# A change to a kernel

A Trainium2 kernel in raw Bass. Each change is traced through the code before it is run; then its result is given, and at the end why.

## The inputs

From the reference program:

~~~python
kernel_name = 'mk_xattn_ffn_d1_seqx_r8_371e19'
~~~

The reference program's inputs, by name, type and shape:

~~~text
x: float32 [32, 64, 128]
ctx_1024: float32 [32, 64, 128]
L0_xattn_Wq: float32 [128, 128]
L0_xattn_bq: float32 [128]
L0_xattn_Wk: float32 [128, 128]
L0_xattn_bk: float32 [128]
L0_xattn_Wv: float32 [128, 128]
L0_xattn_bv: float32 [128]
L0_ffn_gate_w: float32 [128, 8]
L0_ffn_gate_b: float32 [8]
L0_ffn_w1: float32 [8, 128, 1024]
L0_ffn_b1: float32 [8, 1024]
L0_ffn_w2: float32 [8, 512, 128]
L0_ffn_b2: float32 [8, 128]
~~~

## The kernel

This version passes the check below. Parts that the changes do not touch are left out, as marked.

~~~python
from contextlib import ExitStack
import numpy as np
import concourse.bass as bass
from concourse import mybir
F32 = mybir.dt.float32
BF16 = mybir.dt.bfloat16
I32 = mybir.dt.int32
ALU = mybir.AluOpType
ACT = mybir.ActivationFunctionType
AX = mybir.AxisListType.X
P = 128
BATCH, SEQ, D = 32, 64, 128
TOK = BATCH * SEQ
NT = TOK // P
G = NT // 2
SLOTS = SEQ // 2
E = 8
FF = 512
FC = FF // P
CH = 2
XT = 256
MAX_TILES = (CH * TOK - E) // XT + E
HALVES = XT // P
AHEAD = 3
NCOL = HALVES * (MAX_TILES + AHEAD)
QUAD = D // 4
# ... lines 27 to 40 stand in the diff
           (0, 1, 0): (0, 1), (0, 1, 1): (2, 1), (1, 1, 0): (2, -1), (1, 1, 1): (0, 1)}
def constants():
    sig = lambda v: 1.0 / (1.0 + np.exp(-v))
    decay, base = 0.1, 0.5
    dop, ser, nor = ((1 - decay) * base + decay * sig(v) for v in (0.7, 0.8, 0.6))
    mem_scale = 0.4 * dop + 0.3 * ser + 0.3 * nor
    c = np.zeros((P, NCONST), np.float64)
    def put(name, v):
        c[:, COL[name][0]:COL[name][1]] = np.asarray(v, np.float64).reshape(P, -1)
    s, k = np.arange(SEQ), np.arange(SLOTS)
    ang = 2 * np.pi * np.outer(s, k) / SEQ
    fwd = np.zeros((P, 2, 2, SLOTS))
    for b in range(2):
        fwd[b * SEQ:(b + 1) * SEQ, 0, b] = np.cos(ang)
        fwd[b * SEQ:(b + 1) * SEQ, 1, b] = -np.sin(ang)
    put("fwd", np.stack([fwd, fwd * mem_scale], 1))
# ... lines 57 to 63 stand in the diff
    turn = weight[:, None] * np.exp(2j * np.pi * np.outer(k, s) / SEQ) / SEQ / 2
    inv = np.zeros((P, 2, 3, P))
    for b in range(4):
        rows, tile, cols = slice(b * SLOTS, (b + 1) * SLOTS), b // 2, slice((b % 2) * SEQ, (b % 2 + 1) * SEQ)
        inv[rows, tile, 0, cols] = turn.real
        inv[rows, tile, 1, cols] = -turn.imag
        inv[rows, tile, 2, cols] = turn.imag
    put("inv", inv)
    lam = np.arange(SEQ) / SEQ
    alpha = float(np.clip(1.0 * (1.0 + 0.5 * (1.5 - 2.0) / 2.0), 0.1, 3.0))
    beta = 2 * 1 + 1 - 2 * 1.5
    wave = np.sin(alpha * lam) * np.cos(-2.0 * lam + beta * lam ** 2)
    put("wave", np.tile(1.0 + 0.1 * wave, 2))
# ... lines 77 to 79 left out
    put("iota", np.tile(np.arange(P), (P, 1)))
    put("pcol", np.arange(P))
    put("choice", np.tile(1 + np.arange(CH * NT), (P, 1)))
    put("rev", np.tile(E - np.arange(E), (P, 1)))
    put("steps", np.tile(XT * np.arange(E), (P, 1)))
    reset = np.ones((P, E, NT))
# ... lines 86 to 88 left out
    put("dc", np.tile(SEQ * (np.arange(P) % SLOTS == 0), (P, 1)))
    put("pick", np.eye(P)[:, :3])
    nyq = np.zeros((BATCH, NT, P))
# ... lines 92 to 94 left out
class Steps:
    def __init__(self, eng, sem):
        self.eng, self.sem, self.n, self.base = eng, sem, 0, 0
    def done(self, ins):
        ins.then_inc(self.sem, 1)
        self.n += 1
    def settle(self):
        self.eng.wait_ge(self.sem, self.base + self.n)
    def enter(self, at, per_body):
        self.start, self.per_body = self.n, per_body
        self.base, self.n = self.start + at * per_body, 0
    def leave(self, times):
        assert self.n == self.per_body, (self.n, self.per_body)
        self.base, self.n = 0, self.start + times * self.per_body
def build(nc, x, ctx_in, wq, bq, wk, bk, wv, bv, gate_w, gate_b, w1, b1, w2, b2, cst, nyq, out, mem_scale):
    xn_dram = nc.dram_tensor("xn_rows", [TOK, D], F32, kind="Internal").ap()
    y_rows = CH * TOK + P * NCOL
    y_dram = nc.dram_tensor("y_rows", [y_rows, D], F32, kind="Internal").ap()
    tiles = lambda ap: ap.rearrange("(t p) d -> p t d", p=P)
    x_t, ctx_t, out_t, xn_t = tiles(x), tiles(ctx_in), tiles(out), tiles(xn_dram)
    with ExitStack() as ctx:
        def sb(name, shape, dt=F32):
            return ctx.enter_context(nc.sbuf_tensor(name, shape, dt))
        def sem(name):
            return ctx.enter_context(nc.semaphore(name))
        const = sb("const", [P, NCONST])
        nyq_inv = sb("nyq_inv", [BATCH, NT * P])
        xq = sb("xq", [P, CH, NT, D])
        x_sb, q_sb = xq[:, 0], xq[:, 1]
        ctx_sb = sb("ctx_sb", [P, NT, D])
        x1_sb = sb("x1_sb", [P, NT, D])
        w_raw = sb("w_raw", [P, 3, D])
        basis = sb("basis", [P, 3, 2, 2 * D])
        bias3 = sb("bias3", [3, 3, D])
        bsplit = sb("bsplit", [3, 4, 3 * D])
        bhalf = sb("bhalf", [3, 3, 3 * D], BF16)
        bbasis = sb("bbasis", [3, 3, 2 * D], BF16)
        dc3 = sb("dc3", [3, P], BF16)
        gw_sb = sb("gw_sb", [P, E])
        gb_sb = sb("gb_sb", [P, 1, E])
        w1_sb = sb("w1_sb", [P, E, 2 * FF])
        w2_sb = sb("w2_sb", [P, E * FC, D])
        b1_rows = sb("b1_rows", [E * 2 * FC, P])
        b2_sb = sb("b2_sb", [P, E, D])
# ... lines 139 to 147 stand in the diff
        prod1 = sb("prod1", [P, 4, 256])
        half1 = sb("half1", [P, 4, 128])
        prod2 = sb("prod2", [P, 4, 256])
        half2 = sb("half2", [P, 4, 128])
# ... lines 152 to 158 stand in the diff
        mat2_n = sb("mat2_n", [BATCH, 2, 2, 64])
        sums_n = sb("sums_n", [BATCH, 14 * QUAD])
        logit = sb("logit", [P, NT, E])
        logit2 = sb("logit2", [P, NT, E])
        rt = sb("rt", [P, 6, NT, E])
        hot = sb("hot", [P, CH, NT, E])
        chosen = sb("chosen", [P, E, NT])
        ranks = sb("ranks", [P, E, NT])
        slot_e = sb("slot_e", [P, E, NT])
# ... lines 168 to 170 left out
        tri_b = sb("tri_b", [P, P], BF16)
        ones_b = sb("ones_b", [P, P], BF16)
# ... lines 173 to 182 left out
        taken = sb("taken", [1, 1])
# ... lines 184 to 187 left out
        silu = sb("silu", [P, FC, XT])
        act = sb("act", [P, FC, XT])
        y_sb = sb("y_sb", [P, 2, HALVES, D])
        x_now = sb("x_now", [P, HALVES, D])
        y_in = xq
        xnT = res = ctx_sb
        bank = ctx.enter_context(nc.psum_tensor("bank", [P, 8, 512], F32))
        def C(name, rows=P):
            return const[0:rows, COL[name][0]:COL[name][1]]
        def sums_from(m2, s):
            n0 = m2[:, 0].rearrange("p q (c d) -> p q c d", d=QUAD)
            n1 = m2[:, 1].rearrange("p q (c d) -> p q c d", d=QUAD)
# ... lines 200 to 214 stand in the diff
                             "half2_ready", "sums_ready", "att_done", "x1_ready"))
        var2_ready, sd2_ready, scale2_ready, xn_ready, xn_out, xn_turned, xnT_ready, gate_done = (
            sem(n) for n in ("var2_ready", "sd2_ready", "scale2_ready", "xn_ready", "xn_out", "xn_turned",
                             "xnT_ready", "gate_done"))
        gap_ready, gap_exp, rowsum_ready, counted, bounds_ready, hots_ready, listed, rows_ready = (
            sem(n) for n in ("gap_ready", "gap_exp", "rowsum_ready", "counted", "bounds_ready", "hots_ready",
                             "listed", "rows_ready"))
        gathered = [[sem(f"gathered{par}{h}") for h in range(HALVES)] for par in range(2)]
        scattered = [[sem(f"scattered{par}{h}") for h in range(HALVES)] for par in range(2)]
        x_moved, xT_turned, xT_ready, up_done, silu_ready, act_ready, down_done, y_ready = (
            sem(n) for n in ("x_moved", "xT_turned", "xT_ready", "up_done", "silu_ready", "act_ready", "down_done", "y_ready"))
        gather_list, scatter_list = sem("gather_list"), sem("scatter_list")
        y_in_s = [sem(f"y_in{c}") for c in range(4)]
        res_ready, out_done = sem("res_ready"), sem("out_done")
# ... lines 229 to 238 stand in the diff
                sp.wait_ge(xn_ready, 4 * (c + 1))
                sp.dma_start(xn_t[:, 4 * c:4 * c + 4, :], q_sb[:, 4 * c:4 * c + 4, :]).then_inc(xn_out, 16)
            sp.wait_ge(bounds_ready, 1)
            last = sp.value_load(bounds[0:1, 2 * E - 1:2 * E], min_val=E, max_val=MAX_TILES)
            for h in range(HALVES):
                sp.wait_ge(scattered[0][h], ((last + 1) // 2) * 16 + 16)
                sp.wait_ge(scattered[1][h], (last // 2) * 16 + 32)
            sp.wait_ge(xn_out, 64)
            y_back = y_dram[0:CH * TOK].rearrange("(c t p) d -> p c t d", p=P, c=CH)
            for c in range(4):
                for j in range(CH):
                    sp.dma_start(y_in[:, j, 4 * c:4 * c + 4, :], y_back[:, j, 4 * c:4 * c + 4, :]).then_inc(y_in_s[c], 16)
            for c in range(4):
                sp.wait_ge(res_ready, 4 * (c + 1))
                sp.dma_start(out_t[:, 4 * c:4 * c + 4, :], res[:, 4 * c:4 * c + 4, :]).then_inc(out_done, 16)
# ... lines 254 to 260 stand in the diff
            a.dma_start(b2_sb[:].rearrange("p e d -> p (e d)"),
# ... lines 262 to 280 stand in the diff
                                     ACT.Copy).then_inc(spec_ready, 1)
# ... lines 282 to 293 stand in the diff
            keep_q(G - 2, 0)
            keep_q(G - 1, 1)
            for n, part in enumerate((range(0, NT - 4), range(NT - 4, NT))):
                at = slice(part[0], part[-1] + 1)
                a.wait_ge(var2_ready, n + 1)
                nc.scalar.activation(tok[:, 3, at], tok[:, 2, at], ACT.Sqrt).then_inc(sd2_ready, 1)
                a.wait_ge(scale2_ready, n + 1)
                for t in part:
                    nc.scalar.activation(q_sb[:, t, :], x1_sb[:, t, :], ACT.Identity,
                                         bias=tok[:, 10, t:t + 1], scale=tok[:, 4, t:t + 1]).then_inc(xn_ready, 1)
            a.wait_ge(gap_ready, 1)
            nc.scalar.activation(tok[:, 13, :], tok[:, 12, :], ACT.Exp).then_inc(gap_exp, 1)
            a.wait_ge(bounds_ready, 1)
            a.wait_ge(b1_ready, 1)
            with a.Fori(0, E) as e:
                first = a.value_load(bounds[0:1, bass.ds(e, 1)], min_val=0, max_val=MAX_TILES)
                end = a.value_load(bounds[0:1, bass.ds(e + E, 1)], min_val=1, max_val=MAX_TILES)
                with a.Fori(first, end) as t:
                    for c in range(FC):
                        a.wait_ge(up_done, FC * t + c + 1)
                        nc.scalar.activation(silu[:, c, :], bank[:, c, XT:2 * XT], ACT.Silu,
                                             bias=b1_col[:, bass.ds(e * (2 * FC) + (FC + c), 1)]).then_inc(silu_ready, 1)
        @block.vector
        def _(v):
            st = Steps(v, v_step)
            def op(fn, *args, **kw):
                if st.n:
# ... lines 321 to 336 stand in the diff
                st.done(tt(tok[:, 1, part], me, mo, ALU.subtract))
                st.done(tt(tok[:, 2, part], ve, vo, ALU.add))
                st.settle()
                st.done(ts(tok[:, 0, part], tok[:, 0, part], 0.5, None, ALU.mult))
                st.done(tt(tok[:, 1, part], tok[:, 1, part], tok[:, 1, part], ALU.mult))
                op(stt, tok[:, 1, part], tok[:, 1, part], D / 4.0, tok[:, 2, part], ALU.mult, ALU.add)
                st.settle()
                st.done(ts(tok[:, 2, part], tok[:, 1, part], 1.0 / D, LN_EPS, ALU.mult, ALU.add))
                return ts(tok[:, 1, part], tok[:, 1, part], 1.0 / D, None, ALU.mult)
            def ln_rstd(part):
                st.done(nc.vector.reciprocal(tok[:, 4, part], tok[:, 3, part]))
                op(tt, tok[:, 5, part], tok[:, 4, part], tok[:, 4, part], ALU.mult)
                op(tt, tok[:, 5, part], tok[:, 5, part], tok[:, 2, part], ALU.mult)
# ... lines 350 to 411 stand in the diff
                return last
            def combine(half, dst):
                h = half[:].rearrange("p (i q) n -> p i q n", i=2)
                st.done(tt(dst[:, :, 0, :], h[:, :, 0, 0:64], h[:, :, 1, 64:128], ALU.subtract))
                st.done(tt(dst[:, :, 1, :], h[:, :, 0, 64:128], h[:, :, 1, 0:64], ALU.add))
            def residual(g, par):
                v.wait_ge(att_done, g + 1)
                pair = bass.ds(2 * g, 2)
                tt(x1_sb[:, pair, :], x_sb[:, pair, :], bank[:, 6 + par, 0:256].rearrange("p (t d) -> p t d", t=2),
                   ALU.add).then_inc(x1_ready, 1)
# ... lines 422 to 428 left out
            def finish_sums(g, par):
                (o, n0, n1), (o2, m0, m1) = sums_from(mat2, sums[:, par])
                tt(o, n0, n1, ALU.add)
                tt(o2, m0, m1, ALU.subtract).then_inc(sums_ready, 1)
            def stage(g, par, has_before=True, has_residual=True):
                qk = bank[:, 2 + par, :].rearrange("p (s n) -> p s n", s=2)
                left = lambda i, q: q_basis[:, par, :].rearrange(
                    "p (i q j c) -> p i q j c", i=2, q=2, c=QUAD)[:, i, q]
                v.wait_ge(q_basis_ready, g + 1)
                multiply(left, qk[:, 1, :], prod1).then_inc(prod1_ready, 1)
# ... lines 439 to 442 left out
                if has_before:
                    st.settle()
                    finish_sums(g - 1, 1 - par)
                v.wait_ge(half1_ready, g + 1)
                combine(half1, mat)
                if has_residual:
                    residual_stats(g - 2)
                st.settle()
                m = lambda i, q: mat[:, i, q, :].rearrange("p (j c) -> p j c", c=QUAD)
# ... lines 452 to 458 stand in the diff
                    stage(2 * i + 2 + par, par)
                st.leave(G // 2 - 1)
            first = slice(0, NT - 4)
            rest = slice(NT - 4, NT)
            st.settle()
            ln_moments(first).then_inc(var2_ready, 1)
            finish(G - 1, 1)
            st.settle()
            finish_sums(G - 1, 1)
            def scale2(part, n):
# ... lines 469 to 472 left out
                stt(tok[:, 10, part], tok[:, 4, part], -1.0, tok[:, 0, part], ALU.mult, ALU.mult).then_inc(scale2_ready, 1)
# ... lines 474 to 481 left out
            for b in range(NT // 4):
                v.wait_ge(xn_turned, b + 1)
                cp(xnT[:, 4 * b:4 * b + 4, :].rearrange("p t n -> p (t n)"), bank[:, b, :]).then_inc(xnT_ready, 1)
            wide = lambda ap: ap.unsqueeze(2).to_broadcast([P, NT, E])
            rev = C("rev").unsqueeze(1).to_broadcast([P, NT, E])
# ... lines 487 to 498 left out
            tt(tok[:, 12, :], tok[:, 15, :], tok[:, 11, :], ALU.subtract).then_inc(gap_ready, 1)
            by_e = lambda ap: ap.rearrange("p t e -> p e t")
            op(tt, chosen[:], by_e(hot[:, 0]), by_e(hot[:, 1]), ALU.add)
            op(nc.vector.tensor_tensor_scan, ranks[:].rearrange("p e t -> p (e t)"), C("reset"),
               chosen[:].rearrange("p e t -> p (e t)"), 0.0, ALU.mult, ALU.add)
            st.settle()
            cp(rowsum[:], ranks[:, :, NT - 1]).then_inc(rowsum_ready, 1)
# ... lines 506 to 511 left out
            op(nc.vector.tensor_tensor_scan, ex[:, 2, :], C("ones")[:, 0:E], ex[:, 1, :], 0.0, ALU.mult, ALU.add)
# ... lines 513 to 515 left out
            cp(bounds[:, E:2 * E], ex[:, 2, :]).then_inc(bounds_ready, 1)
# ... lines 517 to 533 left out
            tt(hot_val[:, :, 1, :], hot_hi[:], C("choice").unsqueeze(2).to_broadcast(shape_hi), ALU.mult).then_inc(hots_ready, 1)
# ... lines 535 to 544 left out
            ts(gather_all[:], row[:, 4, :], 0.0, None, ALU.max).then_inc(rows_ready, 1)
# ... lines 546 to 549 left out
            def keep_xT(n):
                v.wait_ge(xT_turned, n + 1)
                cp(xT[:], bank[:, 4, 0:XT]).then_inc(xT_ready, 1)
            def move_x(n):
                cp(x_now[:], xg[:, bass.ds(n % 2, 1)].rearrange("p o h d -> p (o h) d")).then_inc(x_moved, 1)
# ... lines 555 to 561 left out
            with v.Fori(0, E) as e:
                first = v.value_load(bounds[0:1, bass.ds(e, 1)], min_val=0, max_val=MAX_TILES)
                end = v.value_load(bounds[0:1, bass.ds(e + E, 1)], min_val=1, max_val=MAX_TILES)
                with v.Fori(first, end) as t:
                    v.wait_ge(down_done, t + 1)
                    for c in range(FC):
                        v.wait_ge(silu_ready, FC * t + c + 1)
                        stt(act[:, c, :], bank[:, c, 0:XT], b1_col[:, bass.ds(e * (2 * FC) + c, 1)],
                            silu[:, c, :], ALU.add, ALU.mult).then_inc(act_ready, 1)
# ... lines 571 to 575 left out
                    tt(y_sb[:, bass.ds(t % 2, 1)].rearrange("p o h d -> p (o h) d"), bank[:, 5:7, 0:D],
                       b2_sb[:, bass.ds(e, 1), :].to_broadcast([P, HALVES, D]), ALU.add).then_inc(y_ready, 1)
                    for h in range(HALVES):
                        v.wait_ge(gathered[0][h], (t // 2) * 16 + 32)
                        v.wait_ge(gathered[1][h], ((t + 1) // 2) * 16 + 16)
                    move_x(t + 2)
            for c in range(4):
                v.wait_ge(y_in_s[c], 32)
                for t in range(4 * c, 4 * c + 4):
                    op(stt, res[:, t, :], y_in[:, 0, t, :], tok[:, 6, t:t + 1], x1_sb[:, t, :], ALU.mult, ALU.add)
                    st.settle()
                    stt(res[:, t, :], y_in[:, 1, t, :], tok[:, 7, t:t + 1], res[:, t, :], ALU.mult, ALU.add).then_inc(res_ready, 1)
        @block.gpsimd
# ... lines 589 to 624 stand in the diff
            p.wait_ge(rows_ready, 1)
            p.wait_ge(bounds_ready, 1)
            last = p.value_load(bounds[0:1, 2 * E - 1:2 * E], min_val=E, max_val=MAX_TILES)
            def take_waits():
                tt(taken[:], C("pcol", 1), C("pcol", 1), ALU.add)
            def gather(t, par):
                nc.gpsimd.tensor_copy(gather_now[:, par, :], gather_all[:, bass.ds(HALVES * t, HALVES)]).then_inc(gather_list, 1)
                p.wait_ge(gather_list, t + 1)
                take_waits()
                for h in range(HALVES):
                    nc.gpsimd.indirect_dma_start(
                        out=xg[:, par, h, :], out_offset=None, in_=xn_dram,
                        in_offset=bass.IndirectOffsetOnAxis(ap=gather_now[:, par, h:h + 1], axis=0)).then_inc(gathered[par][h], 16)
            def scatter(t, par, pair):
                for h in range(HALVES):
                    p.wait_ge(scattered[par][h], 16 * pair + 16 * (1 + par))
                nc.gpsimd.tensor_copy(scatter_now[:, par, :], scatter_all[:, bass.ds(HALVES * t, HALVES)]).then_inc(scatter_list, 1)
# ... lines 642 to 659 left out
            with p.Fori(last // 2, (last + 1) // 2) as i:
                scatter(2 * i, 0, i)
        @block.tensor
        def _(pe):
            pe.sem_inc(act_ready, FC)
            pe.sem_inc(down_done, 1)
            pe.sem_inc(y_ready, 1)
            mm, tr = nc.tensor.matmul, nc.tensor.transpose
            ident = C("ident")
            pe.wait_ge(const_in, 16)
            pe.wait_ge(w_in, 48)
            for i in range(3):
# ... lines 672 to 696 stand in the diff
            def project(g):
                pe.wait_ge(spec_ready, g + 1)
                if g >= 2:
                    pe.wait_ge(prod2_ready, g - 1)
                par = g % 2
                for i in range(3):
                    dst = bank[:, 2 + par, 256 * i:256 * i + 256] if i < 2 else bank[:, 4 + par, 0:256]
                    src = spec[:, par, min(i, 1)]
                    mm(dst, src[:, 0], basis[:, i, 0, :], start=True, stop=False)
                    mm(dst, src[:, 1], basis[:, i, 1, :], start=False, stop=False)
                    last = mm(dst, dc3[:], bbasis[:, i, :], start=False, stop=True)
                last.then_inc(proj_done, 1)
            def inverse(g):
                pe.wait_ge(sums_ready, g + 1)
                if g >= 2:
                    pe.wait_ge(x1_ready, g - 1)
                s = sums[:, g % 2, :].rearrange("p (n d) -> p n d", d=QUAD)
                inv = C("inv").rearrange("p (j m n) -> p j m n", j=2, m=3)
                for j in range(2):
                    at = bank[:, 6 + g % 2, 128 * j:128 * j + 128]
                    o = at.rearrange("p (q d) -> p q d", q=4)
                    mm(at, inv[:, j, 0], sums[:, g % 2, 4 * QUAD:8 * QUAD], start=True, stop=False, skip_group_check=True)
                    mm(o[:, 0:3:2], inv[:, j, 1], s[:, 3:12:8][:, ::-1], start=False, stop=False, skip_group_check=True)
                    mm(o[:, 1:4:2], inv[:, j, 2], s[:, 0:9:8][:, ::-1], start=False, stop=False, skip_group_check=True)
                    last = mm(at, nyq_inv[:, (2 * g + j) * P:(2 * g + j + 1) * P], sums_n[:, 4 * QUAD:8 * QUAD],
# ... lines 722 to 747 stand in the diff
            pe.wait_ge(prod2_ready, G)
            for t in range(NT):
                pe.wait_ge(xn_ready, t + 1)
                last = tr(bank[:, t // 4, (t % 4) * P:(t % 4 + 1) * P], q_sb[:, t, :], ident)
                if t % 4 == 3:
                    last.then_inc(xn_turned, 1)
            for t in range(NT):
                pe.wait_ge(xnT_ready, t // 4 + 1)
                mm(bank[:, 4, t * E:(t + 1) * E], xnT[:, t, :], gw_sb[:], start=True, stop=True).then_inc(gate_done, 1)
            pe.wait_ge(rowsum_ready, 1)
            mm(bank[:, 3, 0:E], tri_b[:], rowsum[:], start=True, stop=True)
            mm(bank[:, 3, E:2 * E], ones_b[:], rowsum[:], start=True, stop=True).then_inc(counted, 1)
            pe.wait_ge(hots_ready, 1)
            for n in range(CH * NT):
                last = mm(bank[:, 7, 0:2 * NCOL], hot_lo[:, n, :], hot_val[:, n].rearrange("p a c -> p (a c)"),
                          start=(n == 0), stop=(n == CH * NT - 1))
            last.then_inc(listed, 1)
            def turn_x():
                for h in range(HALVES):
                    last = tr(bank[:, 4, h * P:(h + 1) * P], x_now[:, h, :], ident)
                last.then_inc(xT_turned, 1)
# ... lines 769 to 772 left out
            for e in range(E):
                first = pe.value_load(bounds[0:1, e:e + 1], min_val=0, max_val=MAX_TILES)
                end = pe.value_load(bounds[0:1, E + e:E + e + 1], min_val=1, max_val=MAX_TILES)
                with pe.Fori(first, end) as t:
                    pe.wait_ge(xT_ready, t + 1)
                    for c in range(FC):
                        pe.wait_ge(act_ready, FC * t + c + 1)
# ... lines 780 to 785 left out
                    for c in range(FC):
                        pe.wait_ge(act_ready, FC * t + FC + c + 1)
                        for h in range(HALVES):
                            last = mm(bank[:, 5 + h, 0:D], act[:, c, h * P:(h + 1) * P], w2_sb[:, e * FC + c, :],
                                      start=(c == 0), stop=(c == FC - 1))
                    last.then_inc(down_done, 1)
_INS = ["x", "ctx_1024", "L0_xattn_Wq", "L0_xattn_bq", "L0_xattn_Wk", "L0_xattn_bk", "L0_xattn_Wv", "L0_xattn_bv",
        "L0_ffn_gate_w", "L0_ffn_gate_b", "L0_ffn_w1", "L0_ffn_b1", "L0_ffn_w2", "L0_ffn_b2"]
def kernel(**inputs):
# ... lines 795 to 797 left out
    arrays, args = {}, []
    for name in _INS:
# ... lines 800 to 803 left out
        args.append(nc.dram_tensor(f"in_{name}", arr.shape, mybir.dt.from_np(arr.dtype), kind="ExternalInput").ap())
    cst, nyq, mem_scale = constants()
    for name, arr in (("const_table", cst), ("const_nyquist", nyq)):
        arrays[name] = arr
        args.append(nc.dram_tensor(name, arr.shape, F32, kind="ExternalInput").ap())
# ... lines 809 to 812 left out
~~~

## The check

Each version is built for the chip and then run in the instruction-level simulator with its race detector on. The run must end, and the outputs must be finite and agree with the reference within bounds. A version can fail by a data race, a semaphore race, a deadlock, NaN or inf, wrong values, a read of memory that it has not written, or a refusal by the build. The simulator fills memory that was never written with NaN and refuses most reads of bytes that still belong to an earlier tile.

## Change 1, to the kernel above

~~~diff
--- before.py
+++ after.py
@@ -27,14 +27,15 @@
 NEG = -3.0e38
 LN_EPS = 1e-5
 LOGISTIC_R, LOGISTIC_N = 3.9, 10
-_W = [("fwd", 2 * 128), ("alt", 2), ("inv", 2 * 3 * 128), ("wave", 1), ("ident", 128), ("tri", 128),
-      ("ones", 128), ("iota", 128), ("pcol", 1), ("choice", CH * NT), ("rev", E), ("steps", E),
-      ("reset", E * NT), ("dummy", NCOL), ("dc", 128), ("pick", 3)]
+_W = [("ident", 128), ("fwd", 2 * 128), ("alt", 2 * 2), ("wave", 1), ("dc", 128), ("pick", 3),
+      ("inv", 2 * 3 * 128), ("tri", 128), ("ones", 128), ("iota", 128), ("pcol", 1), ("choice", CH * NT),
+      ("rev", E), ("steps", E), ("reset", E * NT), ("dummy", NCOL)]
 COL, _at = {}, 0
 for _name, _n in _W:
     COL[_name] = (_at, _at + _n)
     _at += _n
 NCONST = _at
+NFIRST = COL["inv"][0]
 FROM_RE = {(0, 0, 0): (0, 1), (0, 0, 1): (2, 1), (1, 0, 0): (2, -1), (1, 0, 1): (0, 1),
            (0, 1, 0): (1, 1), (0, 1, 1): (3, 1), (1, 1, 0): (3, 1), (1, 1, 1): (1, -1)}
 FROM_IM = {(0, 0, 0): (1, -1), (0, 0, 1): (3, -1), (1, 0, 0): (3, -1), (1, 0, 1): (1, 1),
@@ -57,7 +58,7 @@
     alt = np.zeros((P, 2))
     for b in range(2):
         alt[b * SEQ:(b + 1) * SEQ, b] = (-1.0) ** s
-    put("alt", alt)
+    put("alt", np.concatenate([alt, alt * mem_scale], 1))
     freq = np.arange(SEQ, dtype=np.float64)
     cubed = np.exp(3j * 1.5 * np.arctan(np.log(freq + 1e-10)))
     weight = np.array([cubed[0]] + [cubed[j] + np.conj(cubed[SEQ - j]) for j in range(1, SLOTS)])
@@ -139,9 +140,6 @@
         b1_col = sb("b1_col", [P, E * 2 * FC])
         stats = sb("stats", [P, NT, 6])
         tok = sb("tok", [P, 16, NT])
-        alt_q = sb("alt_q", [P, NT, 2])
-        alt_m = sb("alt_m", [P, NT, 2])
-        alt_c = sb("alt_c", [P, 2])
         spec = sb("spec", [P, 2, 2, 2, P])
         spec_n = sb("spec_n", [P, 2, BATCH])
         q_basis = sb("q_basis", [P, 2, 256])
@@ -152,7 +150,7 @@
         mat = sb("mat", [P, 2, 2, 64])
         mat2 = sb("mat2", [P, 2, 2, 64])
         sums = sb("sums", [P, 2, 14 * QUAD])
-        qkv_n = sb("qkv_n", [BATCH, 3, 256])
+        q_n = sb("q_n", [BATCH, 256])
         prod_n = sb("prod_n", [BATCH, 4, 256])
         half_n = sb("half_n", [BATCH, 4, 128])
         mat_n = sb("mat_n", [BATCH, 2, 2, 64])
@@ -200,15 +198,16 @@
             add = s.rearrange("p (q r d) -> p q r d", q=2, d=QUAD)[:, :, 0:5:4]
             sub = s[:, 3 * QUAD:9 * QUAD].rearrange("p (q r d) -> p q r d", q=2, d=QUAD)[:, :, 0:3:2]
             return (add, n0[:, :, ::-1], n1), (sub, n0[:, ::-1, ::-1], n1[:, ::-1])
-        const_in, x_in, ctx_in_s, w_in, small_in = (sem(n) for n in ("const_in", "x_in", "ctx_in", "w_in", "small_in"))
+        const_in, rest_in, ctx_in_s, w_in, small_in = (sem(n) for n in ("const_in", "rest_in", "ctx_in", "w_in", "small_in"))
+        x_in = [sem(f"x_in{c}") for c in range(2)]
         w1_in, w2_in, nyq_in = sem("w1_in"), sem("w2_in"), sem("nyq_in")
-        w_turned, basis_ready, bias_ready, b1_turned, b1_ready = (
-            sem(n) for n in ("w_turned", "basis_ready", "bias_ready", "b1_turned", "b1_ready"))
+        w_turned, basis_ready, parts_ready, bias_ready, b1_turned, b1_ready = (
+            sem(n) for n in ("w_turned", "basis_ready", "parts_ready", "bias_ready", "b1_turned", "b1_ready"))
         v_step, p_step, a_step = sem("v_step"), sem("p_step"), sem("a_step")
-        var_ready, sd_ready, norm2_ready, norm_ready, exp_ready, scale_ready = (
-            sem(n) for n in ("var_ready", "sd_ready", "norm2_ready", "norm_ready", "exp_ready", "scale_ready"))
-        alt_ready, q_ready, nyq_dft, nyq_spec, nyq_proj, nyq_qkv, nyq_sums = (
-            sem(n) for n in ("alt_ready", "q_ready", "nyq_dft", "nyq_spec", "nyq_proj", "nyq_qkv", "nyq_sums"))
+        var_ready, sd_ready, norm_ready, exp_ready, scale_ready = (
+            sem(n) for n in ("var_ready", "sd_ready", "norm_ready", "exp_ready", "scale_ready"))
+        q_ready, nyq_dft, nyq_spec, nyq_proj, nyq_q, nyq_prod, nyq_half, nyq_sums = (
+            sem(n) for n in ("q_ready", "nyq_dft", "nyq_spec", "nyq_proj", "nyq_q", "nyq_prod", "nyq_half", "nyq_sums"))
         q_basis_ready = sem("q_basis_ready")
         dft_done, spec_ready, proj_done, prod1_ready, half1_ready, prod2_ready, half2_ready, sums_ready, att_done, x1_ready = (
             sem(n) for n in ("dft_done", "spec_ready", "proj_done", "prod1_ready", "half1_ready", "prod2_ready",
@@ -229,10 +228,11 @@
         block = ctx.enter_context(nc.Block())
         @block.sync
         def _(sp):
-            sp.dma_start(const[:], cst).then_inc(const_in, 16)
-            sp.dma_start(x_sb[:], x_t).then_inc(x_in, 16)
-            for i, w in enumerate((wq, wk, wv)):
-                sp.dma_start(w_raw[:, i, :], w).then_inc(w_in, 16)
+            for c in range(2):
+                sp.dma_start(x_sb[:, 8 * c:8 * c + 8, :], x_t[:, 8 * c:8 * c + 8, :]).then_inc(x_in[c], 16)
+            sp.dma_start(ctx_sb[:], ctx_t).then_inc(ctx_in_s, 16)
+            sp.dma_start(const[:, NFIRST:], cst[:, NFIRST:]).then_inc(rest_in, 16)
+            sp.dma_start(nyq_inv[:], nyq).then_inc(nyq_in, 16)
             sp.dma_start(w1_sb[:], w1.rearrange("e d h -> d e h")).then_inc(w1_in, 16)
             sp.dma_start(w2_sb[:], w2.rearrange("e (c f) d -> f (e c) d", f=P)).then_inc(w2_in, 16)
             for c in range(4):
@@ -254,7 +254,9 @@
             sp.wait_ge(out_done, 64)
         @block.scalar
         def _(a):
-            a.dma_start(ctx_sb[:], ctx_t).then_inc(ctx_in_s, 16)
+            a.dma_start(const[:, 0:NFIRST], cst[:, 0:NFIRST]).then_inc(const_in, 16)
+            for i, w in enumerate((wq, wk, wv)):
+                a.dma_start(w_raw[:, i, :], w).then_inc(w_in, 16)
             for i, b in enumerate((bq, bk, bv)):
                 a.dma_start(bias3[:, i, :], b.partition_broadcast(3)).then_inc(small_in, 16)
             a.dma_start(b1_rows[:], b1.rearrange("e (c f) -> (e c) f", f=P)).then_inc(small_in, 16)
@@ -262,19 +264,26 @@
                         b2.rearrange("e d -> (e d)").partition_broadcast(P)).then_inc(small_in, 16)
             a.dma_start(gw_sb[:], gate_w).then_inc(small_in, 16)
             a.dma_start(gb_sb[:, 0, :], gate_b.partition_broadcast(P)).then_inc(small_in, 16)
-            a.dma_start(nyq_inv[:], nyq).then_inc(nyq_in, 16)
+            a.wait_ge(w_turned, 1)
+            turned = bank[:, 6, 0:3 * D].rearrange("p (s d) -> p s d", s=3)
+            def to_basis(m, table):
+                for (r, ri, c), (part, sign) in table.items():
+                    at = r * 128 + ri * 64 + c * QUAD
+                    nc.scalar.activation(basis[:, :, m, at:at + QUAD], turned[:, :, part * QUAD:(part + 1) * QUAD],
+                                         ACT.Copy, scale=float(sign)).then_inc(basis_ready, 1)
+            to_basis(0, FROM_RE)
             a.wait_ge(var_ready, 1)
             nc.scalar.activation(tok[:, 3, :], tok[:, 2, :], ACT.Sqrt).then_inc(sd_ready, 1)
-            a.wait_ge(norm2_ready, 1)
-            nc.scalar.activation(tok[:, 6, :], tok[:, 5, :], ACT.Sqrt).then_inc(norm_ready, 1)
+            nc.scalar.activation(tok[:, 6, :], tok[:, 1, :], ACT.Sqrt, scale=float(D)).then_inc(sd_ready, 1)
+            nc.scalar.activation(taken[:], C("wave", 1), ACT.Exp)
             a.wait_ge(norm_ready, 1)
-            nc.scalar.activation(tok[:, 7, :], tok[:, 6, :], ACT.Exp, scale=-1.0).then_inc(exp_ready, 1)
+            nc.scalar.activation(tok[:, 7, :], tok[:, 5, :], ACT.Exp, scale=-1.0).then_inc(exp_ready, 1)
+            to_basis(1, FROM_IM)
             a.wait_ge(scale_ready, 1)
-            with a.Fori(0, NT) as t:
-                nc.scalar.activation(q_sb[:, bass.ds(t, 1), :], x_sb[:, bass.ds(t, 1), :], ACT.Identity,
-                                     bias=tok[:, 10, bass.ds(t, 1)], scale=tok[:, 9, bass.ds(t, 1)]).then_inc(q_ready, 1)
-            a.wait_ge(nyq_dft, 1)
-            nc.scalar.activation(spec_n[:], bank[:, 7, 0:2 * BATCH], ACT.Copy).then_inc(nyq_spec, 1)
+            def normalise(tiles):
+                for t in tiles:
+                    nc.scalar.activation(q_sb[:, t, :], x_sb[:, t, :], ACT.Identity,
+                                         bias=tok[:, 10, t:t + 1], scale=tok[:, 9, t:t + 1]).then_inc(q_ready, 1)
             def keep_spectra(g, par):
                 a.wait_ge(dft_done, g + 1)
                 nc.scalar.activation(spec[:, par].rearrange("p s r n -> p (s r n)"), bank[:, par, :],
@@ -282,12 +291,20 @@
             def keep_q(g, par):
                 a.wait_ge(proj_done, g + 1)
                 nc.scalar.activation(q_basis[:, par, :], bank[:, 2 + par, 0:256], ACT.Copy).then_inc(q_basis_ready, 1)
+            normalise(range(0, 4))
             keep_spectra(0, 0)
+            normalise(range(4, 8))
+            keep_spectra(1, 1)
+            normalise(range(8, NT))
+            keep_q(0, 0)
+            a.wait_ge(nyq_dft, 1)
+            nc.scalar.activation(spec_n[:], bank[:, 7, 0:2 * BATCH], ACT.Copy).then_inc(nyq_spec, 1)
             a.wait_ge(nyq_proj, 1)
-            nc.scalar.activation(qkv_n[:, 0:2, :], bank[0:BATCH, 3, :], ACT.Copy).then_inc(a_step, 1)
-            nc.scalar.activation(qkv_n[:, 2, :], bank[0:BATCH, 5, 0:256], ACT.Copy).then_inc(nyq_qkv, 1)
-            keep_spectra(1, 1)
-            with a.Fori(0, G // 2 - 1) as i:
+            nc.scalar.activation(q_n[:], bank[0:BATCH, 6, 0:256], ACT.Copy).then_inc(nyq_q, 1)
+            keep_spectra(2, 0)
+            keep_q(1, 1)
+            keep_spectra(3, 1)
+            with a.Fori(1, G // 2 - 1) as i:
                 for par in range(2):
                     keep_q(2 * i + par, par)
                     keep_spectra(2 * i + 2 + par, par)
@@ -321,16 +338,6 @@
                     st.settle()
                 st.done(fn(*args, **kw))
             tt, ts, stt, cp = nc.vector.tensor_tensor, nc.vector.tensor_scalar, nc.vector.scalar_tensor_tensor, nc.vector.tensor_copy
-            v.wait_ge(const_in, 16)
-            op(cp, tri_b[:], C("tri"))
-            op(cp, ones_b[:], C("ones"))
-            op(cp, dc3[:], C("dc", 3))
-            def ln_stats(src, ready):
-                with v.Fori(0, NT) as t:
-                    last = nc.vector.bn_stats(stats[:, bass.ds(t, 1), :], src[:, bass.ds(t, 1), :])
-                    st.enter(t, 1)
-                    st.done(last)
-                    st.leave(NT)
             def ln_moments(part):
                 me, mo, ve, vo = (stats[:, part, j] for j in (1, 4, 2, 5))
                 st.done(tt(tok[:, 0, part], me, mo, ALU.add))
@@ -350,62 +357,44 @@
                 op(ts, tok[:, 5, part], tok[:, 5, part], -0.5, 1.5, ALU.mult, ALU.add)
                 op(tt, tok[:, 4, part], tok[:, 4, part], tok[:, 5, part], ALU.mult)
             every = slice(0, NT)
-            v.wait_ge(x_in, 16)
-            ln_stats(x_sb, x_in)
+            for c in range(2):
+                v.wait_ge(x_in[c], 16)
+                for t in range(8 * c, 8 * c + 8):
+                    st.done(nc.vector.bn_stats(stats[:, t, :], x_sb[:, t, :]))
             st.settle()
             ln_moments(every).then_inc(var_ready, 1)
+            v.wait_ge(const_in, 16)
+            st.done(cp(dc3[:], C("dc", 3)))
             v.wait_ge(var_ready, 1)
-            v.wait_ge(sd_ready, 1)
+            v.wait_ge(sd_ready, 2)
             ln_rstd(every)
-            op(tt, tok[:, 5, :], tok[:, 4, :], tok[:, 4, :], ALU.mult)
-            st.settle()
-            stt(tok[:, 5, :], tok[:, 5, :], float(D), tok[:, 1, :], ALU.mult, ALU.mult).then_inc(norm2_ready, 1)
-            v.wait_ge(exp_ready, 1)
-            op(ts, tok[:, 8, :], tok[:, 7, :], 1.0, None, ALU.add)
-            op(nc.vector.reciprocal, tok[:, 8, :], tok[:, 8, :])
-            for _ in range(LOGISTIC_N):
-                op(ts, tok[:, 7, :], tok[:, 8, :], -1.0, 1.0, ALU.mult, ALU.add)
-                op(stt, tok[:, 8, :], tok[:, 8, :], LOGISTIC_R, tok[:, 7, :], ALU.mult, ALU.mult)
-            op(ts, tok[:, 8, :], tok[:, 8, :], -0.5, 0.1, ALU.add, ALU.mult)
-            op(ts, tok[:, 8, :], tok[:, 8, :], 1.0, C("wave"), ALU.add, ALU.mult)
-            op(tt, tok[:, 9, :], tok[:, 8, :], tok[:, 4, :], ALU.mult)
-            st.settle()
-            stt(tok[:, 10, :], tok[:, 9, :], -1.0, tok[:, 0, :], ALU.mult, ALU.mult).then_inc(scale_ready, 1)
-            v.wait_ge(scale_ready, 1)
-            alt_b = C("alt").unsqueeze(1).to_broadcast([P, NT, 2])
-            tt(alt_q[:], alt_b, tok[:, 9, :].unsqueeze(2).to_broadcast([P, NT, 2]), ALU.mult).then_inc(alt_ready, 1)
-            tt(alt_m[:], alt_b, tok[:, 10, :].unsqueeze(2).to_broadcast([P, NT, 2]), ALU.mult).then_inc(alt_ready, 1)
-            ts(alt_c[:], C("alt"), mem_scale, None, ALU.mult).then_inc(alt_ready, 1)
-            v.wait_ge(w_turned, 1)
-            turned = bank[:, 6, 0:3 * D].rearrange("p (s d) -> p s d", s=3)
-            for m, table in enumerate((FROM_RE, FROM_IM)):
-                for (r, ri, c), (part, sign) in table.items():
-                    at = r * 128 + ri * 64 + c * QUAD
-                    ts(basis[:, :, m, at:at + QUAD], turned[:, :, part * QUAD:(part + 1) * QUAD],
-                       float(sign), None, ALU.mult).then_inc(basis_ready, 1)
-            v.wait_ge(small_in, 16 * 7)
-            flat = bias3[:, :, :].rearrange("p s d -> p (s d)")
-            op(cp, bhalf[:, 0, :], flat)
-            op(tt, bsplit[:, 0, :], flat, bhalf[:, 0, :], ALU.subtract)
-            op(cp, bhalf[:, 1, :], bsplit[:, 0, :])
-            op(tt, bsplit[:, 1, :], bsplit[:, 0, :], bhalf[:, 1, :], ALU.subtract)
-            pick = C("pick", 3)
-            op(ts, bsplit[:, 2, :], bhalf[:, 0, :], pick[:, 0:1], None, ALU.mult)
-            op(stt, bsplit[:, 3, :], bhalf[:, 1, :], pick[:, 1:2], bsplit[:, 2, :], ALU.mult, ALU.add)
-            op(stt, bsplit[:, 2, :], bsplit[:, 1, :], pick[:, 2:3], bsplit[:, 3, :], ALU.mult, ALU.add)
+            st.settle()
+            tt(tok[:, 5, :], tok[:, 4, :], tok[:, 6, :], ALU.mult).then_inc(norm_ready, 1)
+            v.wait_ge(parts_ready, 1)
             parts = bsplit[:, 2, :].rearrange("p (s d) -> p s d", s=3)
-            st.settle()
             for (r, ri, c), (part, sign) in FROM_RE.items():
                 at = r * 128 + ri * 64 + c * QUAD
                 ts(bbasis[:, :, at:at + QUAD], parts[:, :, part * QUAD:(part + 1) * QUAD], float(sign), None,
                    ALU.mult).then_inc(bias_ready, 1)
+            v.wait_ge(exp_ready, 1)
+            op(ts, tok[:, 8, :], tok[:, 7, :], 1.0, None, ALU.add)
+            op(nc.vector.reciprocal, tok[:, 8, :], tok[:, 8, :])
+            op(ts, tok[:, 8, :], tok[:, 8, :], -LOGISTIC_R, None, ALU.mult)
+            for _ in range(LOGISTIC_N):
+                op(stt, tok[:, 8, :], tok[:, 8, :], LOGISTIC_R, tok[:, 8, :], ALU.add, ALU.mult)
+            op(ts, tok[:, 8, :], tok[:, 8, :], -0.1 / LOGISTIC_R, 0.95, ALU.mult, ALU.add)
+            op(stt, tok[:, 9, :], tok[:, 8, :], C("wave"), tok[:, 4, :], ALU.mult, ALU.mult)
+            st.settle()
+            stt(tok[:, 10, :], tok[:, 9, :], -1.0, tok[:, 0, :], ALU.mult, ALU.mult).then_inc(scale_ready, 1)
             v.wait_ge(b1_turned, 1)
-            st.settle()
-            cp(b1_col[:], bank[:, 6, 0:E * 2 * FC]).then_inc(b1_ready, 1)
-            def multiply(left, right_of, prod):
+            cp(b1_col[:], bank[:, 5, 0:E * 2 * FC]).then_inc(b1_ready, 1)
+            v.wait_ge(rest_in, 16)
+            st.done(cp(tri_b[:], C("tri")))
+            st.done(cp(ones_b[:], C("ones")))
+            def multiply(left, right_of, prod, rows=P):
                 for i in range(2):
                     for qri in range(2):
-                        l = left(i, qri).unsqueeze(2).to_broadcast([P, 2, 4, QUAD])
+                        l = left(i, qri).unsqueeze(2).to_broadcast([rows, 2, 4, QUAD])
                         r = right_of.rearrange("p (j m c) -> p j m c", j=2, c=QUAD)
                         o = prod[:, 2 * i + qri, :].rearrange("p (j m c) -> p j m c", j=2, c=QUAD)
                         last = tt(o, l, r, ALU.mult)
@@ -452,7 +441,21 @@
                 multiply(m, bank[:, 4 + par, 0:256], prod2).then_inc(prod2_ready, 1)
             STAGE_STEPS = 2 + 2 + 2
             stage(0, 0, has_before=False, has_residual=False)
+            by_row = lambda ap: ap.rearrange("p (i q j c) -> p i q j c", i=2, q=2, c=QUAD)
+            v.wait_ge(nyq_q, 1)
+            multiply(lambda i, q: by_row(q_n[:])[:, i, q], bank[0:BATCH, 6, 256:512], prod_n, BATCH).then_inc(nyq_prod, 1)
             stage(1, 1, has_residual=False)
+            v.wait_ge(nyq_half, 1)
+            combine(half_n, mat_n)
+            st.settle()
+            multiply(lambda i, q: mat_n[:, i, q, :].rearrange("p (j c) -> p j c", c=QUAD), bank[0:BATCH, 7, 128:384],
+                     prod_n, BATCH).then_inc(nyq_prod, 1)
+            v.wait_ge(nyq_half, 2)
+            combine(half_n, mat2_n)
+            st.settle()
+            (o, n0, n1), (o2, m0, m1) = sums_from(mat2_n, sums_n)
+            tt(o, n0, n1, ALU.add)
+            tt(o2, m0, m1, ALU.subtract).then_inc(nyq_sums, 1)
             with v.Fori(0, G // 2 - 1) as i:
                 st.enter(i, 2 * STAGE_STEPS)
                 for par in range(2):
@@ -589,36 +592,36 @@
         def _(p):
             st = Steps(p, p_step)
             tt = nc.gpsimd.tensor_tensor
-            def op(*args):
+            p.wait_ge(small_in, 16 * 7)
+            p.wait_ge(const_in, 16)
+            flat = bias3[:, :, :].rearrange("p s d -> p (s d)")
+            copy = nc.gpsimd.tensor_copy
+            pick = lambda i: C("pick", 3)[:, i:i + 1].to_broadcast([3, 3 * D])
+            def chain(fn, *args):
                 if st.n:
                     st.settle()
-                st.done(tt(*args))
-            def hamilton_n(left, right, dst):
-                for i in range(2):
-                    for qri in range(2):
-                        l = left[:, i, qri, :].rearrange("p (j c) -> p j c", c=QUAD).unsqueeze(2).to_broadcast([BATCH, 2, 4, QUAD])
-                        st.done(tt(prod_n[:, 2 * i + qri, :].rearrange("p (j m c) -> p j m c", j=2, c=QUAD), l,
-                                   right.rearrange("p (j m c) -> p j m c", j=2, c=QUAD), ALU.mult))
-                op(half_n[:], prod_n[:, :, 0:128], prod_n[:, :, 128:256], ALU.add)
-                h = half_n[:].rearrange("p (i q) n -> p i q n", i=2)
-                st.settle()
-                st.done(tt(dst[:, :, 0, :], h[:, :, 0, 0:64], h[:, :, 1, 64:128], ALU.subtract))
-                st.done(tt(dst[:, :, 1, :], h[:, :, 0, 64:128], h[:, :, 1, 0:64], ALU.add))
-            p.wait_ge(const_in, 16)
-            p.wait_ge(a_step, 1)
-            p.wait_ge(nyq_qkv, 1)
-            hamilton_n(qkv_n[:, 0, :].rearrange("p (i q n) -> p i q n", i=2, q=2), qkv_n[:, 1, :], mat_n)
-            st.settle()
-            hamilton_n(mat_n, qkv_n[:, 2, :], mat2_n)
-            st.settle()
-            (o, n0, n1), (o2, m0, m1) = sums_from(mat2_n, sums_n)
-            st.done(tt(o, n0, n1, ALU.add))
-            tt(o2, m0, m1, ALU.subtract).then_inc(nyq_sums, 1)
-            with p.Fori(0, G) as g:
+                st.done(fn(*args))
+            chain(copy, bhalf[:, 0, :], flat)
+            chain(tt, bsplit[:, 0, :], flat, bhalf[:, 0, :], ALU.subtract)
+            chain(copy, bhalf[:, 1, :], bsplit[:, 0, :])
+            chain(tt, bsplit[:, 1, :], bsplit[:, 0, :], bhalf[:, 1, :], ALU.subtract)
+            chain(tt, bsplit[:, 0, :], bhalf[:, 0, :], pick(0), ALU.mult)
+            chain(tt, bsplit[:, 2, :], bhalf[:, 1, :], pick(1), ALU.mult)
+            chain(tt, bsplit[:, 3, :], bsplit[:, 1, :], pick(2), ALU.mult)
+            chain(tt, bsplit[:, 0, :], bsplit[:, 0, :], bsplit[:, 2, :], ALU.add)
+            st.settle()
+            tt(bsplit[:, 2, :], bsplit[:, 0, :], bsplit[:, 3, :], ALU.add).then_inc(parts_ready, 1)
+            def add_halves(g):
                 p.wait_ge(prod1_ready, g + 1)
                 tt(half1[:], prod1[:, :, 0:128], prod1[:, :, 128:256], ALU.add).then_inc(half1_ready, 1)
                 p.wait_ge(prod2_ready, g + 1)
                 tt(half2[:], prod2[:, :, 0:128], prod2[:, :, 128:256], ALU.add).then_inc(half2_ready, 1)
+            for g in range(2):
+                add_halves(g)
+                p.wait_ge(nyq_prod, g + 1)
+                tt(half_n[:], prod_n[:, :, 0:128], prod_n[:, :, 128:256], ALU.add).then_inc(nyq_half, 1)
+            with p.Fori(2, G) as g:
+                add_halves(g)
             for n, (par, h) in enumerate((par, h) for par, h in ((0, 0), (0, 1), (1, 0), (1, 1), (1, 0), (1, 1))):
                 at = CH * TOK + P * HALVES * MAX_TILES + 32 * n
                 p.dma_start(y_dram[at:at + 32], const[0:32, 0:D]).then_inc(scattered[par][h], 16)
@@ -672,25 +675,22 @@
                 last = tr(bank[:, 6, i * D:(i + 1) * D], w_raw[:, i, :], ident)
             last.then_inc(w_turned, 1)
             pe.wait_ge(small_in, 16 * 7)
-            pe.wait_ge(alt_ready, 3)
+            tr(bank[:, 5, 0:E * 2 * FC], b1_rows[:], ident[0:E * 2 * FC, 0:E * 2 * FC]).then_inc(b1_turned, 1)
+            def nyquist(s, src):
+                for t in range(NT):
+                    last = mm(bank[:, 7, s * BATCH + 2 * t:s * BATCH + 2 * t + 2], src[:, t, :],
+                              C("alt")[:, 2 * s:2 * s + 2], start=True, stop=True, skip_group_check=True)
+                return last
             pe.wait_ge(ctx_in_s, 16)
-            pe.wait_ge(x_in, 16)
-            for t in range(NT):
-                mm(bank[:, 7, 2 * t:2 * t + 2], x_sb[:, t, :], alt_q[:, t, :], start=(t == 0), stop=False,
-                   skip_group_check=True)
-            mm(bank[:, 7, 0:BATCH], C("ones"), alt_m[:].rearrange("p t b -> p (t b)"), start=False, stop=True,
-               skip_group_check=True)
-            for t in range(NT):
-                last = mm(bank[:, 7, BATCH + 2 * t:BATCH + 2 * t + 2], ctx_sb[:, t, :], alt_c[:], start=True, stop=True,
-                          skip_group_check=True)
-            last.then_inc(nyq_dft, 1)
+            nyquist(1, ctx_sb)
             def dft(g):
                 if g >= 2:
                     pe.wait_ge(spec_ready, g - 1)
-                pe.wait_ge(q_ready, 2 * g + 2)
                 y = bank[:, g % 2, :].rearrange("p (s r n) -> p s r n", s=2, r=2)
-                for j in range(2):
-                    for s, src in enumerate((q_sb, ctx_sb)):
+                for s, src in ((1, ctx_sb), (0, q_sb)):
+                    if s == 0:
+                        pe.wait_ge(q_ready, 2 * g + 2)
+                    for j in range(2):
                         last = mm(y[:, s, :, 64 * j:64 * j + 64], src[:, 2 * g + j, :],
                                   C("fwd")[:, 128 * s:128 * s + 128].rearrange("p (r n) -> p r n", r=2), start=True, stop=True)
                 last.then_inc(dft_done, 1)
@@ -722,26 +722,28 @@
                               start=False, stop=True, skip_group_check=True)
                 last.then_inc(att_done, 1)
             dft(0)
+            pe.wait_ge(basis_ready, 16)
+            pe.wait_ge(bias_ready, 8)
+            project(0)
             dft(1)
-            pe.wait_ge(basis_ready, 16)
+            pe.wait_ge(q_ready, NT)
+            nyquist(0, q_sb).then_inc(nyq_dft, 1)
+            project(1)
+            pe.wait_ge(b1_ready, 1)
             pe.wait_ge(nyq_spec, 1)
             for i in range(3):
-                dst = bank[0:BATCH, 3, 256 * i:256 * i + 256] if i < 2 else bank[0:BATCH, 5, 0:256]
+                dst = bank[0:BATCH, 6, 256 * i:256 * i + 256] if i < 2 else bank[0:BATCH, 7, 128:384]
                 last = mm(dst, spec_n[:, min(i, 1), :], basis[:, i, 0, :], start=True, stop=True)
             last.then_inc(nyq_proj, 1)
-            tr(bank[:, 6, 0:E * 2 * FC], b1_rows[:], ident[0:E * 2 * FC, 0:E * 2 * FC]).then_inc(b1_turned, 1)
-            pe.wait_ge(bias_ready, 8)
-            project(0)
-            pe.wait_ge(nyq_qkv, 1)
-            pe.wait_ge(b1_ready, 1)
-            for g in range(G):
+            dft(2)
+            pe.wait_ge(rest_in, 16)
+            for g in range(1, G):
                 if g + 1 < G:
                     project(g + 1)
                 if g == 1:
                     pe.wait_ge(nyq_in, 16)
                     pe.wait_ge(nyq_sums, 1)
-                if g >= 1:
-                    inverse(g - 1)
+                inverse(g - 1)
                 if g + 2 < G:
                     dft(g + 2)
             inverse(G - 1)
~~~

### Trace

1. Hunks in order.
   - Constant table: reordered, NFIRST added, "alt" 4 wide.
   - Buffers: alt_q, alt_m, alt_c go; qkv_n becomes q_n.
   - Semaphores: rest_in, x_in[2], parts_ready, nyq_q, nyq_prod, nyq_half added; norm2_ready, alt_ready and nyq_qkv go.
   - Queues: sync loads x in halves, ctx, const rest, nyq; scalar loads const first part and weights.
   - ScalarE: builds basis from bank 6, second Sqrt, warm-up Exp into taken, normalise unrolled.
   - VectorE: stats per half, new logistic form, b1_col read from bank 5, Nyquist products.
   - GpSimd: bias split and half sums.
   - TensorE: b1 transpose to bank 5, Nyquist DFT in bank 7, Nyquist projection in banks 6 and 7, new prologue order.

2. Const split. The first part holds ident, fwd, alt, wave, dc, pick. TensorE waits const_in 16 before ident and fwd. `inv`, first read in inverse(0), follows `pe.wait_ge(rest_in, 16)`. VectorE reads tri and ones after its rest_in wait. The GpSimd filler DMA reads const[0:32, 0:128], which is ident, after const_in. ScalarE reads wave after w_turned, and that increment follows TensorE's const_in wait. All are written first.

3. Logistic. Let y = -r·x. Then (y + r)·y = -r·(r·x·(1-x)), so the form carries over. The end, y·(-0.1/r) + 0.95, is 0.1x + 0.95 = 1 + 0.1(x - 0.5), as before. Norm: sqrt(D·tok1) times rstd equals sqrt(D·tok1·rstd²). sd_ready collects 2 increments and VectorE waits for 2. The values agree.

4. Bias parts on GpSimd. Does a write overtake a read? `chain` settles before each op, and the final tt settles too, then parts_ready 1. b0·pick0 + b1·pick1 + b2·pick2 matches the old sum. bsplit 0 is overwritten after bhalf 1 and bsplit 1 have been formed. VectorE waits parts_ready. No operand is in PSUM.

5. Nyquist spectrum. Old: alt·(x·scale + bias); new: alt on q_sb after q_ready 16. Memory side: the second "alt" pair carries mem_scale. Bank 7 columns 0:64 go to spec_n after nyq_dft. Projection i=0,1 fills bank 6 columns 0:512 and i=2 bank 7 columns 128:384, after nyq_spec. Bank 6's earlier reader, to_basis, is finished: basis_ready reaches 8 + 8 = 16 before project(0).

6. Nyquist product handshakes. multiply puts nyq_prod at 1, GpSimd nyq_half at 1, combine reads half_n and settles, the second multiply gives nyq_prod 2, nyq_half 2 follows, then nyq_sums. prod_n is rewritten only after nyq_half 1. GpSimd runs add_halves(0), half_n, add_halves(1), half_n; VectorE runs stage 0, product, stage 1, product. The orders match. TensorE's inverse(0) overwrites bank 6 and inverse(1) bank 7 only after nyq_sums.

7. Could the pipeline deadlock? ScalarE: spectra 0, 1, q 0, Nyquist, spectra 2, q 1, spectra 3, then i=1: q 2, spectra 4, q 3, spectra 5; i=2: q 4, spectra 6, q 5, spectra 7; then q 6 and 7. TensorE: dft 0, project 0, dft 1, project 1, Nyquist projection, dft 2, then at g=1 project 2, nyq_sums wait, inverse 0, dft 3. nyq_sums needs stage 1, which needs q 1, and q 1 follows spectra 2 from dft 2. Nothing needed for it comes later, so no cycle appears. spec par 0 is rewritten only after dft_done 3, and TensorE completes project(0) before dft(2) in program order.

8. Bank 5. TensorE writes `tr(bank[:, 5, 0:E * 2 * FC], ...)`, columns 0:64, then increments b1_turned. VectorE: `v.wait_ge(b1_turned, 1)` then `cp(b1_col[:], bank[:, 5, 0:E * 2 * FC]).then_inc(b1_ready, 1)`. Who writes bank 5 next? project(g) at i=2 uses `bank[:, 4 + par, 0:256]`; for g=1 that is bank 5 columns 0:256, overlapping columns 0:64 on all partitions. TensorE's text is:
   `nyquist(0, q_sb).then_inc(nyq_dft, 1)` / `project(1)` / `pe.wait_ge(b1_ready, 1)`.
   The wait for the copy stands after project(1).

9. Does another wait order the copy before project(1)? TensorE has passed basis_ready 16 (ScalarE), bias_ready 8 (VectorE, issued before the logistic chain), q_ready 16 and spec_ready 2 (ScalarE). project(1) skips its prod2_ready wait because g < 2. ScalarE's q_ready and spec_ready increments depend on scale_ready 1, which VectorE raises in the stt just before the copy. Between scale_ready and spec_ready 2 or q_ready 16, ScalarE waits only on dft_done 1 and 2. proj_done comes later in keep_q(0,0), with no VectorE wait either. So no chain starts at the copy or anything after it.

10. In time, the copy is issued soon after scale_ready, while 16 normalisations, two DFTs and project(0) precede project(1), so the copy would normally finish first and the values be right. That is timing, not order. The Trainium skill page on PSUM says engines must be kept apart by semaphore per bank and quadrant. The pair VectorE read and TensorE write in bank 5 has no such guard. The old code placed b1 in bank 6 and waited b1_ready before the loop containing project(1) and any inverse.

11. Remaining: bank 4 and project(0) meet no reader of older data; bank 3 has none before project(1). ScalarE's write to taken precedes GpSimd's by a long chain of waits. These are ordered.

12. Weighing: sizes, values, buffers and progress hold. The unguarded overlap in bank 5, copy to b1_col against project(1), exists on every schedule as a missing ordering, and the race detector is expected to report it first, ahead of any wrong value.

Verdict before the run: it fails with a data race (chance of passing: 8 in 100).

### Result

The version failed with a data race.

~~~text
PsumBankConflict: PSUM bank conflict (core 0): PE WRITE(bank) and the earlier DVE READ(bank) both use PSUM bank 5, partitions 0-31, and nothing orders them: the earlier instruction is DVE instruction #56 and engine PE is only synchronized with DVE instructions through #55.
Prior Instruction I-413 : DVE TensorCopy wait:S[b1_turned]>=1 out=[dt.float32@b1_col_set:[[64, 128], [1, 64]]] in=[dt.float32@bank_set+2560:[[4096, 128], [1, 64]]]  update:S[b1_ready]++1
Current Instruction I-1300 :  PE Matmult out=[dt.float32@bank_set+2560:[[4096, 128], [1, 256]]] in=[dt.float32@basis_set+1024:[[1536, 128], [1, 256]], dt.float32@spec_set+768:[[1024, 128], [1, 128]]] start_tensor_calc=True stop_tensor_calc=False tile_size=(128, 128) tile_position=(0, 0) 
~~~

## Trying a fix

Step 8 found this fault. I-413 is the DVE copy into b1_col that raises b1_ready; I-1300 is project(1)'s i=2 matmul, which writes 256 columns of bank 5. PE is synchronized with DVE only through #55, one short of the copy, #56. The b1_ready wait must precede project(1).

~~~diff
--- before.py
+++ after.py
@@ -729,6 +729,6 @@
             pe.wait_ge(q_ready, NT)
             nyquist(0, q_sb).then_inc(nyq_dft, 1)
+            pe.wait_ge(b1_ready, 1)
             project(1)
-            pe.wait_ge(b1_ready, 1)
             pe.wait_ge(nyq_spec, 1)
             for i in range(3):
~~~

With the wait first, every write of project(1) follows the copy. The copy needs only b1_turned and earlier VectorE work up to scale_ready, none of which needs project(1), so no cycle arises. The Nyquist projection still stands behind the wait. No wait is dropped and no count changes. The remaining risk is a second conflict hidden by the first, in the reordered prologue or the Nyquist handshakes, though a recount of banks 6 and 7 finds those ordered. Chance of passing: 86 in 100.

The patched version passed the check.

The run confirms that TensorE's order against the copy was the fault the check stopped on, and that no further one showed in the simulator; the patched version was not run on a chip. The patch cures it and keeps the whole change. It gives up any overlap of the copy with `project(1)`, whose first two destinations lie in bank 3. The wait could also stand just after `project(0)`, since the copy needs nothing that follows there.

## Why change 1 failed

The Trainium skill page on PSUM gives the rule: two engines on one bank and quadrant need a semaphore between them. Before the change the b1 transpose used bank 6, and TensorE waited on `b1_ready` before the loop that held `project(1)` and the inverses.

By that page a chip would be exposed too: an overlap raises `PSUM_COLLISION` with mostly wrong reads, and a late copy would take projection data as biases.

The trace in hindsight. Steps 8 and 9 decided the case and hold: step 8 found the pair, and step 9 followed TensorE's waits back to `scale_ready`, the increment just before the copy. Step 10's claim that the copy would normally finish first is an estimate of timing that no run shows. The patched version keeps every other line of the change, so the check accepts the handshakes and buffers weighed in steps 2 to 7 and 11.

To carry over. When a change moves a PSUM result to another bank and reorders the prologue, find the next writer of the new bank and check that a wait that covers the reader precedes it, on the reader's own increment or on one ordered after the reader. A wait that reaches only the instruction before the reader does not order the reader against that writer.
